# A change to a kernel

A Trainium2 kernel in raw Bass. Each change is traced through the code before it is run; then its result is given, and at the end why.

## The inputs

From the reference program:

~~~python
kernel_name = 'mk_perceiver_d1_seqx_r4_5be24a'
~~~

The reference program's inputs, by name, type and shape:

~~~text
x: float32 [4, 256, 256]
ctx_1024: float32 [4, 4096, 256]
L0_xattn_Wq: float32 [256, 256]
L0_xattn_bq: float32 [256]
L0_xattn_Wk: float32 [256, 256]
L0_xattn_bk: float32 [256]
L0_xattn_Wv: float32 [256, 256]
L0_xattn_bv: float32 [256]
L0_xattn_Wo: float32 [256, 256]
L0_xattn_bo: float32 [256]
L0_attn_c_attn_w: float32 [256, 768]
L0_attn_c_attn_b: float32 [768]
L0_attn_c_proj_w: float32 [256, 256]
L0_attn_c_proj_b: float32 [256]
L0_ffn_phi_w: float32 [2048, 256]
L0_ffn_phi_b: float32 [2048]
L0_ffn_expert_w: float32 [64, 256, 256]
L0_ffn_expert_b: float32 [64, 256]
~~~

## The kernel

This version passes the check below. Parts that the changes do not touch are left out, as marked.

~~~python
import math
import struct
from contextlib import ExitStack
from dataclasses import dataclass
import concourse.bass as bass
from concourse import mybir
P = 128
B, S, D = 4, 256, 256
NCTX = 4096
TT = B * S // P
QT = S // P
DH = D // P
# ... lines 13 to 38 left out
def at_least(eng, sem, value):
    if not isinstance(value, int) or value > 0:
        eng.wait_ge(sem, value)
@dataclass
class Carried:
    bank: list
# ... lines 45 to 66 left out
def carried_tensors(nc, st, bank, front, back, first, phib, wide, turned):
    def right(name, shape, dt=F32):
        return st.enter_context(nc.sbuf_tensor(name, shape, dt, side="right"))
# ... lines 70 to 73 left out
    return Carried(bank=bank, wide=wide, sem={n: st.enter_context(nc.semaphore(n)) for n in SIGNALS}, front=front, back=back, first=first, phib=phib,
# ... lines 75 to 82 left out
def heads_of(rows):
    return slice((rows % DH) * HPH, (rows % DH + 1) * HPH)
# ... lines 85 to 91 left out
def store_parts(sp, kept, qk_dram, parts, s):
    rows, _ = qk_stage(s)
    sp.wait_ge(kept.sem["low_g"], s + 1)
    sp.dma_start(qk_dram[rows, s // 4].rearrange("r p t -> p r t"), parts).then_inc(kept.sem[f"parts_out{s % 2}"], 16)
def stack_rows(sp, kept, qk_dram, q_rows, k_rows, s):
    rows, _ = qk_stage(s)
    sp.wait_ge(kept.sem[f"parts_out{s % 2}"], 16 * (s // 2 + 1))
    to = q_rows if rows < DH else k_rows
    first = 0
    for count in range(NPART, 0, -1):
        slots = slice(NPART - count, NPART) if rows < DH else slice(0, count)
        sp.dma_start(to[first * HD:(first + count) * HD, heads_of(rows), :],
                     qk_dram[rows, s // 4, slots].rearrange("r (i h) t -> (r i) h t", i=HD)).then_inc(kept.sem[f"rows_in{s}"], 16)
        first += count
def focus_factor(dve, nc, kept, ident):
    left = LOG_FOCUS
    extra = slice(ROWS, ROWS + NPART)
    for r in range(NPART):
# ... lines 110 to 112 left out
        unit = ident[extra, ROWS + r:ROWS + r + 1]
        if r:
            dve.wait_ge(kept.sem["focus_v"], r)
            nc.vector.scalar_tensor_tensor(out=kept.focus[extra, :], in0=unit, scalar=part, in1=kept.focus[extra, :],
                                           op0=ALU.mult, op1=ALU.add).then_inc(kept.sem["focus_v"], 1)
# ... lines 118 to 123 left out
def key_focus(dve, nc, kept, k_rows, half):
# ... lines 125 to 128 left out
    for h, region in enumerate((slice(0, first), slice(first, second), slice(second, S))):
        keys = k_rows[extra, h, :].rearrange("p (b s) -> p b s", s=S)[:, :, region]
        nc.vector.tensor_scalar(keys, keys, kept.focus[extra, 0:1], None, ALU.add).then_inc(kept.sem["frows_v"], 1)
# ... lines 132 to 148 left out
def cross_attention(nc, x_sb, x_stats, x_mv, ident, kept, x_rows, ctx, ctx_turned, w_qk_rows, b_rows, Wv, Wo, bo,
# ... lines 150 to 152 left out
    SL = phi_b.shape[0]
    PIECE = SL // 2
    PIECE_AT, PIECE_EVERY = NCH + 3, 5
    RING = 3
    with ExitStack() as st:
        def sb(name, shape, dt=F32):
            return st.enter_context(nc.sbuf_tensor(name, shape, dt))
        def sem(name):
            return st.enter_context(nc.semaphore(name))
# ... lines 162 to 202 left out
        bank = kept.bank
        pT, pS, pE, pO = bank[0:2], bank[2:4], bank[4:6], bank[6:8]
# ... lines 205 to 245 left out
        def _(sp):
            chunks = ctx.rearrange("b s d -> (b s) d").rearrange("(n p j) d -> n p (j d)", p=P, j=J)
            def load(m):
                at_least(sp, split_g, m - SLOTS + 1)
                sp.dma_start(ctx_in_sb[:, m % SLOTS, :], chunks[m]).then_inc(ctx_in[m % SLOTS], 16)
            def load_turned(n):
                at_least(sp, ctxTlo_g, n - SLOTS + 1)
# ... lines 253 to 293 left out
        def _(pool):
            nc.gpsimd.memset(ident[:], 0.0).then_inc(ident_ok, 1)
            nc.gpsimd.memset(power[:], -0.5).then_inc(ident_ok, 1)
            pool.wait_ge(ident_ok, 1)
            nc.gpsimd.affine_select(out=ident[:], in_=ident[:], compare_op=ALU.not_equal, fill=1.0, base=0,
# ... lines 299 to 322 left out
            for n in range(NCH, B * NCH):
# ... lines 324 to 327 left out
                if b == 1 and c < B:
# ... lines 329 to 331 left out
                    nc.gpsimd.tensor_tensor(x_sb[:, tiles, :], x_sb[:, tiles, :], bo_all.unsqueeze(1).broadcast_to([P, QT, D]),
                                            ALU.add).then_inc(xbo_g, 1)
# ... lines 334 to 339 left out
            def projection_bias(first, end):
                pool.wait_ge(h_v, TT + end)
                nc.gpsimd.tensor_tensor(x_sb[:, first:end, :], x_sb[:, first:end, :],
                                        kept.b_proj[:].unsqueeze(1).broadcast_to([P, end - first, D]), ALU.add).then_inc(xbo_g, 1)
# ... lines 344 to 362 left out
        def _(pe):
            def queries(b):
                for d in range(DH):
                    at_least(pe, scores_v, QT * NCH * b - (DH - 1 - d))
# ... lines 367 to 370 left out
            def transpose_h(b, to):
                pe.wait_ge(h_v, QT * (b + 1))
                for c in range(DH):
                    for q in range(QT):
                        last = nc.tensor.transpose(to[:, c * S + q * P:c * S + (q + 1) * P], h_nat[:, QT * b + q, c * P:(c + 1) * P], ident[:])
                last.then_inc(h1T_mm, 1)
            def score(b, c):
                n = NCH * b + c
                pe.wait_ge(ctxTlo_g, n + 1)
                for q in range(QT):
                    at_least(pe, scores_v, 2 * n + q - 1)
# ... lines 382 to 388 left out
            def transpose_probs(b, c):
                m = NCH * b + c
                to = probs_banks(c)
                for q in range(QT):
                    pe.wait_ge(exp_a, 2 * m + q + 1)
                    at_least(pe, probsTlo_v, 2 * m + q - 3)
                    for j in range(J):
                        last = nc.tensor.transpose(to[q][:, j * P:(j + 1) * P],
                                                   probs[:, c % 2, q, j * P:(j + 1) * P], ident[:])
                    last.then_inc(probsT_mm, 1)
            def mix(b, c):
# ... lines 400 to 402 left out
                for q in range(QT):
# ... lines 404 to 408 left out
                    for j in range(J):
                        cols = slice(j * P, (j + 1) * P)
                        nc.tensor.matmul(pO[q][:], pT_hi[:, c % 2, q, cols], ctx_both[:, m % RING, j, :, :].rearrange("p k d -> p (k d)"),
                                         start=c == 0 and j == 0, stop=c == NCH - 1 and j == J - 1, skip_group_check=True)
                        last = nc.tensor.matmul(pO[q][:, 0:D], pT_lo[:, c % 2, q, cols], ctx_both[:, m % RING, j, 0, :], start=False,
                                                stop=c == NCH - 1 and j == J - 1, skip_group_check=True)
                last.then_inc(pv_mm, 1)
            def transpose_attended(e, to):
                pe.wait_ge(att_v, QT * (e + 1))
                for c in range(DH):
                    for q in range(QT):
                        last = nc.tensor.transpose(to[:, c * S + q * P:c * S + (q + 1) * P], att[:, q, c * P:(c + 1) * P], ident[:])
                last.then_inc(attT_mm, 1)
            def product(e, to):
                pe.wait_ge(attT_a, e + 1)
                for q in range(QT):
                    rows = slice(e * S + q * P, e * S + (q + 1) * P)
                    for c in range(DH):
                        nc.tensor.matmul(to[:, q * D:(q + 1) * D], h1T[:, c, rows], woT[:, c, :], start=c == 0, stop=False)
# ... lines 428 to 431 left out
            def product_of_norm(e, to):
                for q in range(QT):
                    rows = slice(e * S + q * P, e * S + (q + 1) * P)
                    for c in range(DH):
                        nc.tensor.matmul(to[:, q * D:(q + 1) * D], h1T[:, c, rows], woT[:, c, :], start=q == 0 and c == 0, stop=False,
# ... lines 437 to 444 left out
            def transpose_second(e, to):
                pe.wait_ge(h_v, TT + QT * (e + 1))
                for c in range(DH):
                    for q in range(QT):
                        last = nc.tensor.transpose(to[:, c * S + q * P:c * S + (q + 1) * P],
                                                   h2[:, QT * (e % 2) + q, c * P:(c + 1) * P], ident[:])
                last.then_inc(h2T_mm, 1)
            def project_qk(s):
                rows, tokens_of = qk_stage(s)
                pe.wait_ge(h2T_a, 2)
                pe.wait_ge(wq_a, WQ_A)
                at_least(pe, rest_v, s - 1)
                for c in range(DH):
                    last = nc.tensor.matmul(pS[s % 2][:], kept.w_qkv[:, c, rows * P:(rows + 1) * P], h2T[:, c, tokens_of],
# ... lines 459 to 499 left out
            for c in range(NCH):
# ... lines 501 to 504 left out
                if c == 0:
                    pe.wait_ge(wvo_in, 48)
                    for a in range(DH):
                        for j in range(DH):
                            last = nc.tensor.transpose(pO[1][:, a * D + j * P:a * D + (j + 1) * P],
                                                       w_nat["o"][:, j, a * P:(a + 1) * P], ident[:])
# ... lines 511 to 551 left out
        def _(act):
            def load_phi(k):
                at_least(act, phi_out, 16 * k)
                cols = slice(k % 2 * PIECE, (k % 2 + 1) * PIECE)
                nc.scalar.dma_start(phi_piece[:, 0, :], phi_turned[:, k * PIECE:(k + 1) * PIECE]).then_inc(phi_in, 16)
                nc.scalar.dma_start(phi_piece[:, 1, :], phi_turned[0:1, cols].broadcast_to([P, PIECE])).then_inc(phi_in, 16)
# ... lines 558 to 564 left out
            def first_turned(b, frm):
                act.wait_ge(h1T_mm, b + 1)
                nc.scalar.copy(h1T[:, :, tokens(b)], split_halves(frm[:])).then_inc(h1T_a, 1)
# ... lines 568 to 571 left out
            def ctx_turned_high(n):
                at_least(act, scores_mm, 2 * (n - RING + 1))
                act.wait_ge(ctxT_in[n % SLOTS], arrivals(n))
                nc.scalar.copy(ctxT_hi[:, n % RING, :, :], turned_in[:, n % SLOTS, :, :]).then_inc(ctxThi_a, 1)
            def ctx_high(m):
                at_least(act, pv_mm, m - RING + 1)
                act.wait_ge(ctx_in[m % SLOTS], arrivals(m))
                nc.scalar.copy(ctx_both[:, m % RING, :, 0, :], by_tile(m)).then_inc(ctxhi_a, 1)
# ... lines 580 to 590 left out
            def probs_high(b, c):
                m = NCH * b + c
                for q in range(QT):
                    act.wait_ge(probsT_mm, 2 * m + q + 1)
                    nc.scalar.copy(pT_hi[:, c % 2, q, :], probs_banks(c)[q][:]).then_inc(probsThi_a, 1)
            def attended_turned(e, frm):
                act.wait_ge(attT_mm, e + 1)
                at_least(act, prod_mm, e)
                nc.scalar.copy(attT[:], split_halves(frm[:])).then_inc(attT_a, 1)
            def second_turned(e, frm):
                act.wait_ge(h2T_mm, e + 1)
                nc.scalar.copy(h2T[:, :, tokens(e)], split_halves(frm[:])).then_inc(h2T_a, 1)
            def reorder_weights(a):
                for rows in range(2 * DH):
                    cols = slice(rows * P, (rows + 1) * P)
                    nc.scalar.activation(kept.w_qkv[:, a, cols].rearrange("p (i h) -> p i h", i=HD),
                                         w_by_head[:, a, cols].rearrange("p (h i) -> p i h", i=HD), ACT.Identity,
                                         scale=ATT_SCALE if rows < DH else 1.0).then_inc(wq_a, 1)
            def high_part(s):
                rows, _ = qk_stage(s)
# ... lines 611 to 614 left out
                nc.scalar.activation(parts(s)[:, part_slot(s, 0), :], pS[s % 2][:], ACT.Identity, bias=kept.b_qk[:, rows:rows + 1]).then_inc(high_a, 1)
            def middle_part(s):
                act.wait_ge(rest_v, s + 1)
                nc.scalar.copy(parts(s)[:, part_slot(s, 1), :], rest(s)).then_inc(middle_a, 1)
# ... lines 619 to 646 left out
            nc.scalar.copy(w_qk, pO[0][:].rearrange("p (a d) -> p a d", a=DH)).then_inc(weights_a, 1)
# ... lines 648 to 652 left out
            for c in range(NCH):
# ... lines 654 to 656 left out
                if c == 0:
                    act.wait_ge(weights_mm, WOT_MM)
                    nc.scalar.copy(woT[:], pO[1][:].rearrange("p (a d) -> p a d", a=DH)).then_inc(weights_a, 1)
                if c == 1:
                    act.wait_ge(weights_mm, W2_MM)
                    nc.scalar.copy(w2[:], pO[1][:].rearrange("p (a d) -> p a d", a=DH)).then_inc(weights_a, 1)
# ... lines 663 to 687 left out
        def _(dve):
# ... lines 689 to 691 left out
            def first_statistics(first, end):
# ... lines 693 to 696 left out
                nc.vector.tensor_scalar(ve[:, first:end], mv[:, first:end, 1], LN_EPS, None, ALU.add).then_inc(ve_v, 1)
# ... lines 698 to 704 left out
            def query_bias(b):
                tiles = slice(QT * b, QT * (b + 1))
                at_least(dve, qsum_v, b)
# ... lines 708 to 710 left out
            def add_constant(first, end):
                dve.wait_ge(qsum_v, end // QT)
                nc.vector.tensor_scalar(qbk[:, first:end], qbk[:, first:end], small[:, DH:DH + 1], None, ALU.add).then_inc(qbk_v, 1)
            def queries_low(b):
                for d in range(DH):
                    dve.wait_ge(qkhi_a, DH * b + d + 1)
                    nc.vector.scalar_tensor_tensor(out=qk_lo[:, d, :], in0=pS[d][:, 0:S], scalar=small[:, d:d + 1],
                                                   in1=qk_hi[:, d, :].bitcast(F32), op0=ALU.add, op1=ALU.subtract).then_inc(qklo_v, 1)
            def scores_out(b, c):
                n = NCH * b + c
                for q in range(QT):
                    dve.wait_ge(scores_mm, 2 * n + q + 1)
                    at_least(dve, exp_a, 2 * n + q + 1 - QT * NCH)
                    nc.vector.tensor_scalar(scores[q][:, c * CH:(c + 1) * CH], pS[q][:], qbk[:, b * QT + q:b * QT + q + 1], None,
                                            ALU.add, ALU.max,
# ... lines 726 to 742 left out
            def normalise(b):
                dve.wait_ge(rinv_v, b + 1)
                dve.wait_ge(pv_mm, NCH * (b + 1))
                at_least(dve, attT_mm, b)
                for q in range(QT):
                    nc.vector.tensor_scalar(att[:, q, :], pO[q][:, 0:D], rinv[:, q:q + 1], None, ALU.mult).then_inc(half_v, 1)
                for q in range(QT):
                    dve.wait_ge(half_v, QT * b + q + 1)
                    nc.vector.scalar_tensor_tensor(out=att[:, q, :], in0=pO[q][:, D:2 * D], scalar=rinv[:, q:q + 1], in1=att[:, q, :],
                                                   op0=ALU.mult, op1=ALU.add).then_inc(att_v, 1)
            def add_product(e, frm):
                dve.wait_ge(prod_mm, e + 1)
                dve.wait_ge(xbo_g, B)
                for q in range(QT):
                    t = QT * e + q
                    nc.vector.tensor_tensor(x_sb[:, t, :], frm[:, q * D:(q + 1) * D], x_sb[:, t, :], ALU.add).then_inc(xadd_v, 1)
            def second_statistics(e):
# ... lines 760 to 767 left out
                nc.vector.tensor_scalar(ve2[:, QT * e:QT * (e + 1)], x_mv[:, QT * e:QT * (e + 1), 1], LN_EPS, None, ALU.add).then_inc(ve_v, 1)
            def second_norm(e):
                dve.wait_ge(rstd_g, 2 + e + 1)
                at_least(dve, h2T_mm, e - 1)
# ... lines 772 to 775 left out
            def rest_of(s):
                rows, _ = qk_stage(s)
                dve.wait_ge(high_a, s + 1)
                at_least(dve, low_g, s - 1)
                nc.vector.scalar_tensor_tensor(out=rest(s), in0=pS[s % 2][:], scalar=kept.b_qk[:, rows:rows + 1],
                                               in1=parts(s)[:, part_slot(s, 0), :], op0=ALU.add, op1=ALU.subtract).then_inc(rest_v, 1)
# ... lines 782 to 816 left out
            for c in range(NCH):
# ... lines 818 to 822 left out
                if c == 2:
                    dve.wait_ge(weights_mm, BO_MM)
                    nc.vector.tensor_tensor(bo_all, pO[1][:, 0:D], bo_all, ALU.add).then_inc(small_v, 1)
# ... lines 826 to 845 left out
            for c in range(NCH):
# ... lines 847 to 849 left out
                if c == 0:
                    focus_factor(dve, nc, kept, ident)
# ... lines 852 to 864 left out
def self_attention(nc, x_sb, x_stats, x_mv, x_ve, x_rstd, ident, kept, more, qk_dram, phi_dram):
# ... lines 866 to 869 left out
    with ExitStack() as st:
        def sb(name, shape, dt=F32):
            return st.enter_context(nc.sbuf_tensor(name, shape, dt))
        def sem(name):
            return st.enter_context(nc.semaphore(name))
# ... lines 875 to 889 left out
        bank = kept.bank
        psS, psX, psT, psO = bank[0:3], bank[3], bank[4:7], bank[7]
# ... lines 892 to 930 left out
        def _(pool):
            nc.gpsimd.memset(causal[:], 0.0).then_inc(const_g, 1)
            nc.gpsimd.tensor_copy(ident_bf[:], ident[:]).then_inc(consts_g, 1)
# ... lines 934 to 964 left out
            for i in range(GROUPS):
# ... lines 966 to 972 left out
                if i == 5:
                    pool.wait_ge(h_v, TT + QT * B)
                    nc.gpsimd.tensor_tensor(x_sb[:, QT * LAST:TT, :], x_sb[:, QT * LAST:TT, :],
                                            b_proj[:].unsqueeze(1).broadcast_to([P, QT, D]), ALU.add).then_inc(xb_g, 1)
# ... lines 977 to 988 left out
        def _(pe):
            def project_qk(s):
                rows, tokens = qk_stage(s)
                for c in range(DH):
                    last = nc.tensor.matmul(psX[:], w_qkv[:, c, rows * P:(rows + 1) * P], hT[:, c, tokens],
                                            start=c == 0, stop=c == 1)
                last.then_inc(qk_mm, 1)
            def project_v(s):
                for t in range(2):
                    for c in range(DH):
                        last = nc.tensor.matmul(bank[V_BANK[s]][:, t * D:(t + 1) * D],
# ... lines 1000 to 1002 left out
            def transpose_attended():
                pe.wait_ge(att_v, QT * B)
                for c in range(DH):
                    for q in range(QT):
                        last = nc.tensor.transpose(psT[0][:, c * S + q * P:c * S + (q + 1) * P], kept.att[:, q, c * P:(c + 1) * P], ident[:])
                last.then_inc(attT_mm, 1)
            def product_of_norm():
                for q in range(QT):
                    for c in range(DH):
                        nc.tensor.matmul(psT[2][:, q * D:(q + 1) * D], h1T[:, c, (QT * LAST + q) * P:(QT * LAST + q + 1) * P],
                                         kept.woT[:, c, :], start=q == 0 and c == 0, stop=False, skip_group_check=True)
            def product_of_attended():
                pe.wait_ge(attT_a, B)
                for q in range(QT):
                    for c in range(DH):
                        last = nc.tensor.matmul(psT[2][:, q * D:(q + 1) * D], kept.attT[:, c, q * P:(q + 1) * P], kept.w2[:, c, :],
                                                start=False, stop=c == DH - 1, skip_group_check=True)
                last.then_inc(prod_mm, 1)
            def transpose_second():
                pe.wait_ge(h_v, TT + QT * B)
                for c in range(DH):
                    for q in range(QT):
                        last = nc.tensor.transpose(psX[:, c * S + q * P:c * S + (q + 1) * P],
                                                   kept.h2[:, QT * (LAST % 2) + q, c * P:(c + 1) * P], ident[:])
                last.then_inc(h2T_mm, 1)
            def score(G, part):
                g = G % NG
                to = psS[part]
                at_least(pe, exp_a, 2 * GH * (G - 1) + HEADS_DONE[part] if G else 0)
# ... lines 1032 to 1046 left out
            def transpose(G):
                g = G % NG
                pe.wait_ge(norm_g, 2 * G + 2)
                at_least(pe, pT_a, G)
                at_least(pe, pT_v, 2 * G)
                for h in range(GH):
                    to = psT[h // 2][:, (h % 2) * S:(h % 2 + 1) * S]
                    nc.tensor.transpose(to[:, 0:P], eA[:, g, h, :], ident[:])
                    last = nc.tensor.transpose(to[:, P:S], eB[:, g, h, 0:P], ident[:])
                    if h % 2:
                        last.then_inc(t_mm, 1)
                for h in range(GH):
                    last = nc.tensor.transpose(psT[2][:, h * P:(h + 1) * P], eB[:, g, h, P:S], ident[:])
                last.then_inc(t_mm, 1)
            def mix(G):
                b, g = G // NG, G % NG
                half = g // 2
                if g % 2 == 0:
                    pe.wait_ge(vpad_g, 8 * b + 4 * half + 4)
                    at_least(pe, o_a, DH * b + half)
# ... lines 1067 to 1083 left out
            def transpose_normed(b):
                pe.wait_ge(xh_v, QT * (b + 1))
                for c in range(DH):
                    for q in range(QT):
                        last = nc.tensor.transpose(psS[b][:, c * S + q * P:c * S + (q + 1) * P],
                                                   h_nat[:, QT * b + q, c * P:(c + 1) * P], ident[:])
# ... lines 1090 to 1153 left out
        def _(act):
            def high_part(s):
                rows, _ = qk_stage(s)
                act.wait_ge(qk_mm, s + 1)
                nc.scalar.activation(parts[:, s - 4, part_slot(s, 0), :], psX[:], ACT.Identity, bias=b_qk[:, rows:rows + 1]).then_inc(high_a, 1)
            def middle_part(s):
                act.wait_ge(rest_v, s + 1)
                nc.scalar.copy(parts[:, s - 4, part_slot(s, 1), :], rest[:, s - 4, :]).then_inc(middle_a, 1)
# ... lines 1162 to 1177 left out
            def transposed(G):
                act.wait_ge(t_mm, 3 * G + 1)
                nc.scalar.copy(pT[:, G % 2, 0, :], psT[0][:]).then_inc(pT_a, 1)
            def output(b, half):
                act.wait_ge(av_mm, NG * b + (half + 1) * NG // 2)
                nc.scalar.copy(oT[:, half, b * S:(b + 1) * S], psO[:, half * S:(half + 1) * S]).then_inc(o_a, 1)
            act.wait_ge(attT_mm, B)
            nc.scalar.copy(kept.attT[:], split_halves(psT[0][:])).then_inc(attT_a, 1)
# ... lines 1186 to 1190 left out
            for i in range(GROUPS):
# ... lines 1192 to 1194 left out
                if i + 2 < GROUPS:
                    exps(i + 2, 1)
                    if i == 0:
                        act.wait_ge(h2T_mm, B)
                        nc.scalar.copy(hT[:, :, LAST * S:B * S], split_halves(psX[:])).then_inc(h2T_a, 1)
# ... lines 1200 to 1209 left out
                if i >= GROUPS - 2:
                    b = i - GROUPS + 2
                    act.wait_ge(xhT_mm, b + 1)
                    nc.scalar.copy(hT[:, :, b * S:(b + 1) * S], split_halves(psS[b][:])).then_inc(xhT_a, 1)
            output(LAST, 1)
        @block.vector
        def _(dve):
            def rest_of(s):
                rows, _ = qk_stage(s)
                dve.wait_ge(high_a, s + 1)
                nc.vector.scalar_tensor_tensor(out=rest[:, s - 4, :], in0=psX[:], scalar=b_qk[:, rows:rows + 1],
                                               in1=parts[:, s - 4, part_slot(s, 0), :], op0=ALU.add, op1=ALU.subtract).then_inc(rest_v, 1)
# ... lines 1222 to 1233 left out
            def transposed(G):
                for r in range(1, 3):
                    dve.wait_ge(t_mm, 3 * G + r + 1)
                    nc.vector.tensor_copy(pT[:, G % 2, r, :], psT[r][:]).then_inc(pT_v, 1)
            def values(s):
                dve.wait_ge(v_mm, s + 1)
                nc.vector.tensor_tensor(v_all[:, 2 * s:2 * s + 2, :], bank[V_BANK[s]][:].rearrange("p (t d) -> p t d", t=2),
                                        b_v[:].unsqueeze(1).broadcast_to([P, 2, D]), ALU.add).then_inc(values_v, 1)
            def last_attended():
                for q in range(QT):
                    nc.vector.tensor_scalar(kept.att[:, q, :], bank[6 + q][:, 0:D], kept.rinv[:, q:q + 1], None, ALU.mult).then_inc(half_v, 1)
                for q in range(QT):
                    dve.wait_ge(half_v, q + 1)
                    nc.vector.scalar_tensor_tensor(out=kept.att[:, q, :], in0=bank[6 + q][:, D:2 * D], scalar=kept.rinv[:, q:q + 1],
                                                   in1=kept.att[:, q, :], op0=ALU.mult, op1=ALU.add).then_inc(att_v, 1)
            def last_sums():
                tiles = range(QT * LAST, TT)
                dve.wait_ge(prod_mm, B)
                for q, t in enumerate(tiles):
                    nc.vector.tensor_tensor(x_sb[:, t, :], psT[2][:, q * D:(q + 1) * D], x_sb[:, t, :], ALU.add).then_inc(xadd_v, 1)
# ... lines 1254 to 1260 left out
                nc.vector.tensor_scalar(ve[:], x_mv[:, QT * LAST:TT, 1], LN_EPS, None, ALU.add).then_inc(ve_v, 1)
# ... lines 1262 to 1316 left out
def add_projection(dve, nc, kept, x_sb, b):
    rows = x_sb[:, QT * b:QT * (b + 1), :]
    dve.wait_ge(kept.sem["out_mm"], b + 1)
    nc.vector.tensor_tensor(rows, kept.bank[3][:].rearrange("p (q d) -> p q d", q=QT), rows, ALU.add).then_inc(kept.sem["out_v"], 1)
    dve.wait_ge(kept.sem["out_v"], b + 1)
def output_statistics(dve, nc, x_sb, x_stats, x_mv, x_ve, b, stats_v, mv_v, ve_v, done):
# ... lines 1323 to 1329 left out
    nc.vector.tensor_scalar(x_ve[:, tiles.start:tiles.stop], x_mv[:, tiles.start:tiles.stop, 1], LN_EPS, None, ALU.add).then_inc(ve_v, 1)
def soft_moe(nc, x_sb, x_stats, x_mv, x_ve, x_rstd, ident, kept, disp, highs, y_hi, y_lo, expert_w, expert_b, out):
    NE, HID = expert_w.shape[0], expert_w.shape[2]
    SL = disp[0].shape[1]
    NS = SL // NE
    ST = SL // P
    EPT = P // NS
    LB = SL // 512
    WS = 3
# ... lines 1339 to 1348 left out
    with ExitStack() as st:
        def sb(name, shape, dt=F32):
            return st.enter_context(nc.sbuf_tensor(name, shape, dt))
        def sem(name):
            return st.enter_context(nc.semaphore(name))
        with nc.sbuf_tensor("comb_lo", [P, TT, SL], F32R) as comb_lo:
            pass
        comb = sb("comb", [P, TT, SL])
        with nc.sbuf_tensor("xc_hi", [P, SL], F32R) as xc_hi:
            pass
        xc = sb("xc", [P, 2 * KEPT_PAIRS, D])
        xh = sb("xh", [P, 2, D])
        xhT = sb("xhT", [P, 2, DH, P])
# ... lines 1362 to 1371 left out
        dinv = sb("dinv", [P, LB, EB])
        cneg = sb("cneg", [P, TT, NS])
        csum = sb("csum3", [P, TT, NS])
        cinv = sb("cinv", [P, TT, NS])
        hT = kept.h2T
        h_nat = kept.wide[:].rearrange("p (t d) -> p t d", t=TT)
        phiT = kept.front[:].rearrange("p (c s) -> p c s", c=DH)
        w_more = kept.back[:].rearrange("p (k s) -> p k s", k=WS - 1)
        mixed = phiT[:].rearrange("p a s -> p (a s)").rearrange("p (k d) -> p k d", k=ST)
        w_exp = [a.rearrange("p (n c h) -> p n c h", n=EPT, c=DH)
                 for a in (w_more[:, 0, :], w_more[:, 1, :], hT[:].rearrange("p a t -> p (a t)"))]
        first_hi, wide_hi, front_hi = highs
# ... lines 1384 to 1390 stand in the diff
        def psX(s):
            return bank[(4 + s // 2) % 8][:, (s % 2) * D:(s % 2 + 1) * D]
        w_in, eb_in = [sem(f"w3_in{k}") for k in range(WS)], sem("eb_in")
        rstd_g, h_v, xst_v, xmv_v, xve_v = sem("rstd3_g"), sem("h3_v"), sem("xst3_v"), sem("xmv3_v"), sem("xve3_v")
        x_one_g, dsub_g = kept.sem["x_one_g"], sem("dsub_g")
        pro_mm, pro_v, pro_a = sem("pro3_mm"), sem("pro3_v"), sem("pro3_a")
        L_mm, L_a = sem("L_mm"), sem("L_a")
        dmax_v, dsub_v, dexp_a, dsum_v, dinv_v, dmul_g = (sem(n) for n in ("dmax_v", "dsub_v", "dexp_a", "dsum_v", "dinv_v", "dmul_g"))
        cneg_v, cslot_a, csub_g, cexp_a, csum_v, cinv_v, cmul_g = (sem(n) for n in (
            "cneg_v", "cslot_a", "csub_g", "cexp_a", "csum3_v", "cinv_v", "cmul_g"))
        cT_mm, cT_a, cTlo_v = sem("cT_mm"), sem("cT_a"), sem("cTlo_v")
        yhi_a, ylo_g = sem("yhi_a"), sem("ylo_g")
        xs_mm, clip_v, stat_v, srstd_g, shift_a, tanh_a = (sem(n) for n in (
            "xs_mm", "clip_v", "stat_v", "srstd_g", "shift_a", "tanh_a"))
        xT_mm, xT_a, e_mm, mixed_v = sem("xT_mm"), sem("xT_a"), sem("e_mm"), sem("mixed_v")
        y_mm, y_v, out_done = sem("y_mm"), sem("y_v"), sem("out_done")
        PS_TURN = bank[6:8]
# ... lines 1408 to 1417 left out
            if on_pool(u):
                eng.wait_ge(L_a, u + 1)
            else:
                subtracted(eng, u)
        def by_slot(a):
            return a.rearrange("p (n s) -> p s n", s=NS)
        def unit(u):
            return u // LB, slice(u % LB * 512, (u % LB + 1) * 512)
        def centred(s):
            return xc[:, s, :] if s < 2 * KEPT_PAIRS else disp[0][:, (s - 2 * KEPT_PAIRS) * D:(s - 2 * KEPT_PAIRS + 1) * D]
        def turned_at(s):
# ... lines 1429 to 1434 stand in the diff
        @block.sync
        def _(sp):
            experts = expert_w.rearrange("(k n) (c p) h -> k p n c h", n=EPT, p=P)
            def load(k):
                sp.dma_start(w_exp[k % WS], experts[k]).then_inc(w_in[k % WS], 16)
            for k in range(WS - 1):
                load(k)
            sp.wait_ge(L_mm, LB * TT)
            for j in range(EPT):
                sp.dma_start(mixed[j * NS:(j + 1) * NS, :, :],
                             expert_b.rearrange("(k n) h -> n k h", n=EPT)[j:j + 1].broadcast_to([NS, ST, HID])).then_inc(eb_in, 16)
            load(WS - 1)
            for k in range(WS, ST):
                sp.wait_ge(e_mm, k - WS + 1)
                load(k)
            rows = out.rearrange("b (q p) d -> (b q) p d", p=P)
            for t in range(TT):
                sp.wait_ge(y_v, t + 1)
                sp.dma_start(rows[t], x_sb[:, t, :]).then_inc(out_done, 16)
            sp.wait_ge(out_done, 16 * TT)
        @block.gpsimd
        def _(pool):
# ... lines 1457 to 1460 left out
            def divide_dispatch(u):
                t, cols = unit(u)
                pool.wait_ge(dinv_v, u + 1)
                part = by_expert(disp[t][:, cols])
                nc.gpsimd.tensor_tensor(part, part, dinv[:, u % LB, :].unsqueeze(2).broadcast_to([P, EB, NS]),
                                        ALU.mult).then_inc(dmul_g, 1)
            def subtract_combine(c, first=0, end=LB):
                pool.wait_ge(cneg_v, c + 1)
                for k in range(first, end):
                    part = by_expert(comb[:, c, k * 512:(k + 1) * 512])
                    nc.gpsimd.tensor_tensor(part, part, cneg[:, c, :].unsqueeze(1).broadcast_to([P, EB, NS]),
                                            ALU.add).then_inc(csub_g, 1)
# ... lines 1473 to 1483 left out
            def dispatch_subtract(u):
                t, cols = unit(u)
                pool.wait_ge(dmax_v, u + 1)
                nc.gpsimd.tensor_tensor(by_expert(disp[t][:, cols]), by_expert(comb[:, t, cols]),
# ... lines 1488 to 1510 left out
            def outputs_low(s):
                pool.wait_ge(yhi_a, s + 1)
                nc.gpsimd.tensor_tensor(y_lo[:, s, :], mixed[:, s, :], y_hi[:, s, :].bitcast(F32), ALU.subtract).then_inc(ylo_g, 1)
# ... lines 1514 to 1520 left out
        def _(pe):
            def transpose_h(s):
                pe.wait_ge(h_v, 4)
                for t in range(4):
                    last = nc.tensor.transpose(PS_TURN[s][:, t * P:(t + 1) * P], h_nat[:, 4 + t, s * P:(s + 1) * P], ident[:])
                last.then_inc(pro_mm, 1)
            def logit(u):
                t, cols = unit(u)
                if u >= LB:
                    evicted(pe, u - LB)
                for c in range(DH):
                    last = nc.tensor.matmul(psL[u % 4][:], hT[:, c, t * P:(t + 1) * P], phiT[:, c, cols],
                                            start=c == 0, stop=c == DH - 1)
                last.then_inc(L_mm, 1)
            def early_inputs(t, s):
                pe.wait_ge(dmul_g, LB * t + s // 4 + 1)
                return nc.tensor.matmul(psX(s), disp[t][:, s * P:(s + 1) * P], h_nat[:, t, :],
                                        start=t == 0 and s % 2 == 0, stop=t == TT - 1, skip_group_check=True)
            def slot_inputs(s, first, end):
                for t in range(first, end):
                    pe.wait_ge(dmul_g, LB * t + s // 4 + 1)
                    last = nc.tensor.matmul(psX(s), disp[t][:, s * P:(s + 1) * P], h_nat[:, t, :],
                                            start=t == 0 and s % 2 == 0, stop=t == TT - 1, skip_group_check=True)
                if end == TT:
                    last.then_inc(xs_mm, 1)
# ... lines 1546 to 1561 stand in the diff
                pe.wait_ge(w_in[s % WS], 16 * (s // WS + 1))
                at_least(pe, mixed_v, s - 1)
                for n in range(EPT):
                    rows = slice(n * NS, (n + 1) * NS)
                    for c in range(DH):
                        last = nc.tensor.matmul(psE[s % 2][rows, 0:HID], xhT[:, s % 2, c, rows], w_exp[s % WS][:, n, c, :],
                                                start=c == 0, stop=c == 1)
                last.then_inc(e_mm, 1)
            def mix(t, first, end):
                for s in range(first, end):
                    pe.wait_ge(ylo_g, s + 1)
                    cols = slice(s * P, (s + 1) * P)
                    nc.tensor.matmul(psY[t], comb_hi[t][:, cols], y_hi[:, s, :], start=s == 0 and (t >= TT // 2 or t % 2 == 0),
                                     stop=False, skip_group_check=True)
                    nc.tensor.matmul(psY[t], comb_hi[t][:, cols], y_lo[:, s, :], start=False, stop=False, skip_group_check=True)
                    last = nc.tensor.matmul(psY[t], comb_lo[:, t, cols], y_hi[:, s, :], start=False, stop=s == ST - 1,
                                            skip_group_check=True)
                return last
            for u in range(NU):
                if u == 3:
                    pe.wait_ge(kept.sem["out_v"], B)
# ... lines 1583 to 1595 left out
            for s in range(EARLY - 2, EARLY):
                early_inputs(TT - 2, s)
            for s in range(EARLY, EARLY + 4):
                evicted(pe, NU - LB + (s - EARLY) // 2)
                slot_inputs(s, 0, TT - 1)
            for s in range(EARLY):
                last = early_inputs(TT - 1, s)
            last.then_inc(xs_mm, EARLY)
            for s in range(EARLY, EARLY + 4):
                slot_inputs(s, TT - 1, TT)
            evicted(pe, NU - 2)
            evicted(pe, NU - 1)
# ... lines 1608 to 1615 stand in the diff
                    pe.wait_ge(clip_v, EARLY + 4)
                if turn is not None:
                    transpose_combine(turn[0], turn[1], turn[1] + 2)
                if 1 <= s <= 2:
                    pe.wait_ge(clip_v, 2 * s + 4)
                if s:
                    experts(s - 1)
                if s < 2:
                    slot_inputs(EARLY + 6 + s, 0, TT)
                for t in range(TT // 2):
                    first, end = mixed_until(t, s - 1), mixed_until(t, s)
                    if first == 0 and end > 0:
                        pe.wait_ge(clip_v, 14 if t < 2 else ST)
                        pe.wait_ge(cTlo_v, LB * (t + 1))
                    if end > first:
                        mix(t, first, end)
                    if t == 0 and turn is not None and turn[2] > turn[1] + 2:
                        transpose_combine(turn[0], turn[1] + 2, turn[2])
            experts(ST - 1)
            for t in range(TT // 2):
# ... lines 1636 to 1643 left out
            pe.wait_ge(cTlo_v, LB * (TT // 2 + 1))
# ... lines 1645 to 1648 left out
            for t in range(TT // 2 + 1, TT):
                pe.wait_ge(cTlo_v, LB * (t + 1))
                mix(t, 0, ST).then_inc(y_mm, 1)
        @block.scalar
        def _(act):
            def logits_out(u):
                t, cols = unit(u)
                act.wait_ge(L_mm, u + 1)
                nc.scalar.copy(comb[:, t, cols], psL[u % 4][:]).then_inc(L_a, 1)
            def dispatch_exp(u):
                t, cols = unit(u)
                subtracted(act, u)
                nc.scalar.activation(disp[t][:, cols], disp[t][:, cols], ACT.Exp).then_inc(dexp_a, 1)
            def slot_exp(i):
                c, p = i // NS, i % NS
                act.wait_ge(cneg_v, c + 1)
                column = by_slot(comb[:, c, :])[:, p, :]
                nc.scalar.activation(column, column, ACT.Exp, bias=cneg[:, c, p:p + 1],
                                     accum_out=csum[:, c, p:p + 1]).then_inc(cslot_a, 1)
            def combine_exp(c):
                act.wait_ge(csub_g, LB * (c - SLOTWISE + 1))
                nc.scalar.activation(comb[:, c, :], comb[:, c, :], ACT.Exp).then_inc(cexp_a, 1)
# ... lines 1671 to 1677 stand in the diff
            logits_out(0)
            logits_out(1)
            slot = 0
# ... lines 1681 to 1687 stand in the diff
                    logits_out(v + 2)
                if v >= FIRST_SLOTS:
                    for _ in range(PER_STEP):
                        slot_exp(slot)
                        slot += 1
            def input_tanh(s):
                q = s // 2
                if s % 2 == 0:
                    act.wait_ge(srstd_g, q + 1)
                    nc.scalar.activation(sneg[:, q, :], srstd[:, q, :], ACT.Identity, scale=-1.0).then_inc(shift_a, 1)
                    act.wait_ge(shift_a, 3 * q + 1)
# ... lines 1699 to 1701 left out
                at_least(act, xT_mm, s - 1)
                nc.scalar.activation(xh[:, s % 2, :], centred(s), ACT.Tanh, bias=snmr[:, q, s % 2:s % 2 + 1],
                                     scale=srstd[:, q, s % 2:s % 2 + 1]).then_inc(tanh_a, 1)
            while slot < SLOTWISE * NS:
                slot_exp(slot)
                slot += 1
            combine_exp(SLOTWISE)
            combine_exp(SLOTWISE + 1)
            input_tanh(0)
            for s in range(ST):
                if s + 1 < ST:
# ... lines 1713 to 1719 stand in the diff
                    act.wait_ge(xs_mm, ST)
                if s >= 2:
                    outputs_high(s - 2)
                if s in (8, 10):
                    combine_exp(SLOTWISE + s // 2 - 2)
            outputs_high(ST - 2)
            outputs_high(ST - 1)
            combine_out(TT - 2, 0, LB)
            act.wait_ge(ylo_g, ST)
            combine_out(TT - 1, 0, LB)
        @block.vector
        def _(dve):
# ... lines 1732 to 1735 left out
            nc.vector.tensor_scalar(rest_rows[:], ident[:, 0:1], -1.0, 1.0, ALU.mult, ALU.add).then_inc(pro_v, 1)
# ... lines 1737 to 1739 left out
            def dispatch_max(u):
                t, cols = unit(u)
# ... lines 1742 to 1744 left out
                nc.vector.reduce_max(dmax[:, u % LB, :], by_expert(comb[:, t, cols]), axis=AX.X).then_inc(dmax_v, 1)
            def dispatch_subtract(u):
                t, cols = unit(u)
                dve.wait_ge(dmax_v, u + 1)
                nc.vector.tensor_tensor(by_expert(disp[t][:, cols]), by_expert(psL[u % 4][:]),
                                        dmax[:, u % LB, :].unsqueeze(2).broadcast_to([P, EB, NS]), ALU.subtract).then_inc(dsub_v, 1)
            def dispatch_sum(u):
                t, cols = unit(u)
                dve.wait_ge(dexp_a, u + 1)
                at_least(dve, dinv_v, u - LB + 1)
                nc.vector.reduce_sum(dsum[:, u % LB, :], by_expert(disp[t][:, cols]), axis=AX.X).then_inc(dsum_v, 1)
            def dispatch_invert(u):
                dve.wait_ge(dsum_v, u + 1)
                at_least(dve, dmul_g, u - LB + 1)
# ... lines 1759 to 1762 left out
            def combine_invert(c):
                if c < SLOTWISE:
                    dve.wait_ge(cslot_a, NS * (c + 1))
                else:
                    dve.wait_ge(cexp_a, c - SLOTWISE + 1)
                    nc.vector.reduce_sum(csum[:, c, :], by_slot(comb[:, c, :]), axis=AX.X).then_inc(csum_v, 1)
                    dve.wait_ge(csum_v, c - SLOTWISE + 1)
                nc.vector.reciprocal(cinv[:, c, :], csum[:, c, :]).then_inc(cinv_v, 1)
            dispatch_max(0)
            for v in range(NU + 1):
                if v < NU and not on_pool(v):
# ... lines 1774 to 1783 stand in the diff
                                            ALU.mult, ALU.add).then_inc(pro_v, 1)
                if v:
                    dispatch_sum(v - 1)
                    dispatch_invert(v - 1)
                if v in (4, 11, 18, 25, 28, 31):
                    combine_max((v - 4) // 7 if v < 28 else v // 3 - 5)
                if v in (16, 24):
                    combine_invert(v // 8 - 2)
            def input_statistics(q):
                dve.wait_ge(xs_mm, 2 * q + 2)
                for s in (2 * q, 2 * q + 1):
                    nc.vector.tensor_scalar(centred(s), psX(s), LOW, HIGH, ALU.max, ALU.min).then_inc(clip_v, 1)
                for s in (2 * q, 2 * q + 1):
                    dve.wait_ge(clip_v, s + 1)
                    at_least(dve, stat_v, 5 * q)
                    nc.vector.bn_stats(sstats[:, s % 2, :], centred(s)).then_inc(stat_v, 1)
                for s in (2 * q, 2 * q + 1):
                    dve.wait_ge(stat_v, 5 * q + 1 + s % 2)
                    nc.vector.bn_aggr(smv[:, q, s % 2, :], sstats[:, s % 2, :]).then_inc(stat_v, 1)
                dve.wait_ge(stat_v, 5 * q + 4)
                nc.vector.tensor_scalar(sve[:, q, :], smv[:, q, :, 1], LN_EPS, None, ALU.add).then_inc(stat_v, 1)
            def outputs(s):
                dve.wait_ge(e_mm, s + 1)
                nc.vector.tensor_tensor(mixed[:, s, :], psE[s % 2][:, 0:HID], mixed[:, s, :], ALU.add).then_inc(mixed_v, 1)
            def combine_low(c, first, end):
# ... lines 1809 to 1815 stand in the diff
            combine_invert(2)
            for q in range(5):
                input_statistics(q)
            combine_invert(3)
            input_statistics(5)
            dve.wait_ge(eb_in, 16 * EPT)
            for s in range(ST):
                turn = turned_at(s)
                if turn is not None:
                    combine_low(turn[0], turn[1], turn[1] + 2)
                if s:
# ... lines 1827 to 1836 left out
            for t in range(TT):
                dve.wait_ge(y_mm, t + 1)
                nc.vector.tensor_tensor(x_sb[:, t, :], psY[t][:, 0:HID], x_sb[:, t, :], ALU.add).then_inc(y_v, 1)
def perceiver_block(nc, x_rows, ctx, ctx_turned, w_qk_rows, b_rows, Wv, Wo, bo, c_attn_w, c_attn_b, c_proj_w, c_proj_b,
                    phi_turned, phi_b, expert_w, expert_b, out):
    SL = phi_b.shape[0]
    with ExitStack() as st:
        x_sb = st.enter_context(nc.sbuf_tensor("x_sb", [P, TT, D], F32))
# ... lines 1845 to 1848 left out
        ident = st.enter_context(nc.sbuf_tensor("ident", [P, P], F32))
        with nc.sbuf_tensor("front_hi", [P, DH, SL], F32R, side="right") as front_hi:
# ... lines 1851 to 1854 left out
        with nc.sbuf_tensor("wide_hi", [P, SL], F32R, side="right") as wide_hi:
# ... lines 1856 to 1858 left out
        with nc.sbuf_tensor("first_hi", [P, 4, SL], F32R) as first_hi, nc.sbuf_tensor("y_hi", [P, SL // P, D], F32R) as y_hi, \
                nc.sbuf_tensor("y_lo", [P, SL // P, D], F32R) as y_lo:
            pass
        first = st.enter_context(nc.sbuf_tensor("first", [P, 2 * SL], F32))
        bank = [st.enter_context(nc.psum_tensor(f"ps{i}", [P, 512], F32)) for i in range(8)]
        qk_dram = nc.dram_tensor("qk_parts_dram", (2 * DH, 2, NPART, P, HALF), BF16).ap()
        phi_dram = nc.dram_tensor("phi_less_dram", (P, DH * SL), F32).ap()
        with ExitStack() as until_moe:
            kept = carried_tensors(nc, until_moe, bank, front, back, first, phib, wide, turned)
            cross_attention(nc, x_sb, x_stats, x_mv, ident, kept, x_rows, ctx, ctx_turned, w_qk_rows, b_rows, Wv, Wo, bo,
                            c_attn_w, c_attn_b, c_proj_w, c_proj_b, phi_turned, phi_b, qk_dram, phi_dram)
            more = st.enter_context(nc.sbuf_tensor("more", [P, TT - 2, SL], F32))
            self_attention(nc, x_sb, x_stats, x_mv, x_ve, x_rstd, ident, kept, more, qk_dram, phi_dram)
        disp = [first[:, t * SL:(t + 1) * SL] for t in range(2)] + [more[:, t, :] for t in range(TT - 2)]
        soft_moe(nc, x_sb, x_stats, x_mv, x_ve, x_rstd, ident, kept, disp, (first_hi, wide_hi, front_hi), y_hi, y_lo, expert_w, expert_b, out)
# ... lines 1874 to 1894 left out
~~~

## The check

Each version is built for the chip and then run in the instruction-level simulator with its race detector on. The run must end, and the outputs must be finite and agree with the reference within bounds. A version can fail by a data race, a semaphore race, a deadlock, NaN or inf, wrong values, a read of memory that it has not written, or a refusal by the build. The simulator fills memory that was never written with NaN and refuses most reads of bytes that still belong to an earlier tile.

## Change 1, to the kernel above

~~~diff
--- before.py
+++ after.py
@@ -1384,7 +1384,7 @@
         comb_hi = [first_hi[:, 1, :], first_hi[:, 2, :], first_hi[:, 3, :], wide_hi[:], xc_hi[:], front_hi[:, 0, :], first_hi[:, 0, :],
                    front_hi[:, 1, :]]
         bank = kept.bank
-        psL, psT, psE, psC = bank[0:4], bank[4:6], bank[6:8], bank[0:2]
+        psL, psT, psE, psC = bank[0:4], bank[4], bank[6:8], (bank[0], bank[1], bank[5])
         psY = [bank[2 + t // 2][:, t % 2 * HID:(t % 2 + 1) * HID] for t in range(TT // 2)] + [
             bank[t][:, 0:HID] for t in range(TT // 2, TT)]
         Y_FROM = (6, 7, 8, 9)
@@ -1429,6 +1429,8 @@
             if 4 <= s < 8:
                 return s - 4, 0, LB
             return (s // 2 - 2, s % 2 * 2, s % 2 * 2 + 2) if 12 <= s else None
+        def turn_bank(c, k):
+            return psC[(LB * c + k) % 3 if c < TT - 2 else k % 2]
         def mixed_until(t, s):
             return max(0, min(4 * (s - Y_FROM[t] + 1), s - 2))
         block = st.enter_context(nc.Block())
@@ -1546,16 +1548,16 @@
             def transpose_combine(c, first, end):
                 for k in range(first, end):
                     pe.wait_ge(cmul_g, LB * c + k + 1)
-                    at_least(pe, cTlo_v, LB * c + k - 1)
+                    at_least(pe, cTlo_v, LB * c + k - (2 if c < TT - 2 else 1))
                     for j in range(4):
-                        last = nc.tensor.transpose(psC[k % 2][:, j * P:(j + 1) * P],
+                        last = nc.tensor.transpose(turn_bank(c, k)[:, j * P:(j + 1) * P],
                                                    comb[:, c, (4 * k + j) * P:(4 * k + j + 1) * P], ident[:])
                     last.then_inc(cT_mm, 1)
             def transpose_inputs(s):
                 pe.wait_ge(tanh_a, s + 1)
-                at_least(pe, xT_a, s - 1)
+                at_least(pe, xT_a, s)
                 for c in range(DH):
-                    last = nc.tensor.transpose(psT[s % 2][:, c * P:(c + 1) * P], xh[:, s % 2, c * P:(c + 1) * P], ident[:])
+                    last = nc.tensor.transpose(psT[:, c * P:(c + 1) * P], xh[:, s % 2, c * P:(c + 1) * P], ident[:])
                 last.then_inc(xT_mm, 1)
             def experts(s):
                 pe.wait_ge(xT_a, s + 1)
@@ -1608,8 +1610,8 @@
             slot_inputs(EARLY + 4, 0, TT)
             slot_inputs(EARLY + 5, 0, TT)
             for s in range(ST):
-                if s < 2:
-                    pe.wait_ge(clip_v, 2 * s + 2)
+                if s == 0:
+                    pe.wait_ge(clip_v, 2)
                 transpose_inputs(s)
                 turn = turned_at(s)
                 if s == 4:
@@ -1671,7 +1673,7 @@
             def combine_out(c, first, end):
                 for k in range(first, end):
                     act.wait_ge(cT_mm, LB * c + k + 1)
-                    nc.scalar.copy(comb_hi[c][:, k * 512:(k + 1) * 512], psC[k % 2][:]).then_inc(cT_a, 1)
+                    nc.scalar.copy(comb_hi[c][:, k * 512:(k + 1) * 512], turn_bank(c, k)[:]).then_inc(cT_a, 1)
             def outputs_high(s):
                 act.wait_ge(mixed_v, s + 1)
                 nc.scalar.copy(y_hi[:, s, :], mixed[:, s, :]).then_inc(yhi_a, 1)
@@ -1681,7 +1683,7 @@
             for v in range(NU + 1):
                 if v:
                     dispatch_exp(v - 1)
-                if v == LB + 1:
+                if v == LB:
                     act.wait_ge(pro_mm, 2)
                     nc.scalar.copy(hT[:, 1, HALF:2 * HALF], PS_TURN[1][:]).then_inc(pro_a, 1)
                 if v + 2 < NU:
@@ -1713,7 +1715,7 @@
                     input_tanh(s + 1)
                 act.wait_ge(xT_mm, s + 1)
                 at_least(act, e_mm, s - 1)
-                nc.scalar.copy(xhT[:, s % 2, :, :].rearrange("p c s -> p (c s)"), psT[s % 2][:, 0:DH * P]).then_inc(xT_a, 1)
+                nc.scalar.copy(xhT[:, s % 2, :, :].rearrange("p c s -> p (c s)"), psT[:, 0:DH * P]).then_inc(xT_a, 1)
                 if turned_at(s) is not None:
                     combine_out(*turned_at(s))
                 if s == 2:
@@ -1774,10 +1776,10 @@
                     dispatch_subtract(v)
                 if v + 1 < NU:
                     dispatch_max(v + 1)
-                if v == 2:
+                if v == 1:
                     dve.wait_ge(rstd_g, 2)
                     norm(TT - QT, TT)
-                if v == LB + 1:
+                if v == LB:
                     dve.wait_ge(pro_mm, 1)
                     dve.wait_ge(pro_v, 1)
                     nc.vector.tensor_scalar(hT[:, 0, HALF:2 * HALF], PS_TURN[0][:], rest_rows[:], ident[:, 0:1],
@@ -1809,7 +1811,7 @@
                 for k in range(first, end):
                     cols = slice(k * 512, (k + 1) * 512)
                     dve.wait_ge(cT_a, LB * c + k + 1)
-                    nc.vector.tensor_tensor(comb_lo[:, c, cols], psC[k % 2][:], comb_hi[c][:, cols].bitcast(F32),
+                    nc.vector.tensor_tensor(comb_lo[:, c, cols], turn_bank(c, k)[:], comb_hi[c][:, cols].bitcast(F32),
                                             ALU.subtract).then_inc(cTlo_v, 1)
             combine_max(TT - 2)
             combine_max(TT - 1)
~~~

### Trace

1. The hunks in order.
 - Bank map: `psT` becomes the single `bank[4]`; `psC` becomes banks 0, 1 and 5.
 - New `turn_bank(c, k)`: `psC[(LB*c+k) % 3]` for c < 6, `psC[k % 2]` for c = 6, 7.
 - `transpose_combine`: writes `turn_bank`; the `cTlo_v` wait is one lower for c < 6.
 - `transpose_inputs`: writes bank 4 on every s; the `xT_a` wait rises from s-1 to s.
 - PE loop: the `clip_v >= 4` wait at s = 1 is removed; `clip_v >= 2` at s = 0 stays.
 - `combine_out` (ACT) and `combine_low` (DVE) read `turn_bank`.
 - ACT copy of `PS_TURN[1]` into `hT[:, 1, HALF:2*HALF]` moves from v = LB+1 to v = LB.
 - ACT copy into `xhT` reads bank 4.
 - DVE `norm(TT-QT, TT)` moves from v = 2 to v = 1; the `PS_TURN[0]` op moves to v = LB.

2. Constants. TT = 8. `turned_at` uses halves 0..2 and 2..4 of k and `psL[u % 4]`, which gives LB = 4, SL = 2048, ST = 16, NU = 32. `psX(s)` is bank (4 + s//2) % 8: slots 0,1 in bank 4; 2,3 in 5; 4,5 in 6; 6,7 in 7; 8,9 in 0; 10,11 in 1; 12,13 in 2; 14,15 in 3. The wait `clip_v >= EARLY + 4` before the old banks 0 and 1 must be 12, so EARLY = 8. In the PE loop, `slot_inputs(EARLY + 6 + s)` is slots 14 and 15.

3. Bank 4 as the only `psT`. First writer s = 0: `pe.wait_ge(clip_v, 2)` covers the DVE clips of slots 0 and 1, the last readers of bank 4 as `psX`. For s = 1: `xT_a >= 1` means ACT finished copying bank 4 for s = 0. For s = 8: `xT_a >= 8`; s = 15: `xT_a >= 15`. ACT reads after `xT_mm >= s+1`. Write and read alternate strictly, with increments on the instructions themselves. Did the removed `clip_v >= 4` guard anything else? It guarded bank 5 for `transpose_inputs(1)`, which no longer writes there; `clip_v >= 2*s + 4` before `experts(0)` at s = 1 is 6 and subsumes it.

4. Can the tighter wait close a cycle? PE `transpose_inputs(s)` needs ACT's copy of step s-1. Before that copy ACT runs `input_tanh(s)` (needs `xT_mm >= s-1`), waits `xT_mm >= s`, `e_mm >= s-2`, and earlier `combine_out` of step s-2 (needs transposes PE issued at step s-2) and `outputs_high(s-4)` (needs `mixed_v >= s-3`). `experts(s-3)` is issued at PE step s-2. `tanh_a >= s+1` was already waited and ACT issues `input_tanh(s)` just before that copy, so only the waits `xT_mm >= s` and `e_mm >= s-2` are added, and both come from earlier PE steps. The chain points backward only.

5. Ring of three. Let i = 4c + k. Steps s = 4..7 turn c = 0..3, k 0..3 (i = 0..15); s = 12, 13 turn c = 4 (i = 16..19); s = 14, 15 turn c = 5 (i = 20..23). Bank index i % 3: i=0 bank 0, i=1 bank 1, i=2 bank 5, i=3 bank 0, i=16 bank 1, i=23 bank 5. The previous user of the bank is i-3; its DVE read is complete at `cTlo_v >= i-2`, which is the wait `LB*c + k - 2`. i=3 waits 1 (i=0 read); i=23 waits 21 (i=20 read). DVE's `combine_low` waits `cT_a >= i+1`, so ACT's read precedes DVE's read and both precede the next write. The three engines never share a bank at once, which the Trainium skill, PSUM — Partial Sum Buffer, requires even for read against read. The wait is looser than before, so it adds no deadlock.

6. First uses. i = 0, 1, 2 have waits of value ≤ 0, skipped by `at_least`. Bank 5 at i = 2 (s = 4): its last readers are the clips of slots 2, 3; `clip_v >= 12` at s = 4 covers banks 0, 1 and 5. No `xhT` copy reads bank 5 any more. The accumulation into `psX(2)`, `psX(3)` ended before those clips.

7. Switch to `k % 2` for c = 6. i=24 writes bank 0, waits `cTlo_v >= 23`: reads of i ≤ 22 complete. Last bank-0 user under the ring is i=21 (21 % 3 = 0). i=25 writes bank 1, waits 24; last bank-1 user is i=22. i=26 bank 0 waits 25 (i=24 read). i=31 bank 1 waits 30. DVE increments `cTlo_v` in index order. Every case is covered. The calls for c = 6, 7 lie in left-out lines.

8. Bank 5 as `psY[5]`, bank 4 as `psY[4]`. `mix(5, 0, ST)` is preceded by `pe.wait_ge(cTlo_v, LB*(t+1))` = 24, so DVE's read of i = 23 in bank 5 is complete. This is the reason the ring stops at c = 5: c = 6 and 7 stay off bank 5. `mix(4)` follows `experts(15)`, which waits `xT_a >= 16`, so ACT's last read of bank 4 is done. `mix` for t ≥ 4 has `start` at s = 0, so the bits of banks 4 and 5 are reset before accumulation. `psY[0..3]` in banks 2, 3 are untouched. PE transposes into bank 5 while ACT reads bank 4: different banks.

9. The moved ACT copy. At v = 4 ACT has issued `logits_out` 0..5 (0, 1, then v+2 for v = 0..3) and `dispatch_exp` 0..3, then waits `pro_mm >= 2`. `logits_out(6)` now comes after the wait. Deadlock needs PE's `transpose_h(1)` to depend on `L_a >= 7` or on `dexp_a >= 5`. `logit(u)` waits `evicted(u-4)`, so PE can issue logits up to u = 9 with evictions 0..5, provided the DVE-side subtracts run. The position of `transpose_h` in the `u` loop is in left-out lines 1583 to 1595.

10. The moved DVE op. At v = 4 DVE has issued `dispatch_subtract` up to 4 and `dispatch_max` up to 5, then waits `pro_mm >= 1`. With subtract 4 done, PE can pass `evicted` up to u = 4, so logits up to u = 8 at least. `dispatch_sum(3)` now follows the wait; `logit` itself does not wait on sums. `transpose_h` needs `h_v >= 4`, supplied by `norm` at v = 1, earlier than before. `dispatch_max(5)` needs logit 5, and with subtract 4 the last before the wait, `transpose_h` must sit at u ≤ 8 for no cycle; the printed lines do not fix its place. The consumer is `logit(16)`, and the `pro_v` and `pro_a` counts keep their order: the `rest_rows` increment stays first. The destination `hT[:, :, HALF:2*HALF]` holds tokens of t ≥ 4, not read by logits u < 16, and writes are guarded by `pro_mm`.

11. The moved `norm`. `dve.wait_ge(rstd_g, 2)` at v = 1 comes after `dispatch_max(2)` and before `dispatch_sum(0)`, `dispatch_invert(0)`. A cycle needs Pool's second `rstd_g` increment to sit behind `divide_dispatch(0)`, which waits `dinv_v >= 1`. Pool's order is in left-out lines. Under the old place at v = 2, `dinv_v` had reached 1, so that ordering was possible; the printed lines do not show it. The `h_v` count is unchanged and the data dependence is carried by the wait that moved with the block.

12. Operands and space. All banks are fp32 [128, 512]; shapes are unchanged, each DVE op has one PSUM tensor input, and no SBUF is added.

13. Weighing. The printed bank reassignment closes everywhere. The riskiest new access is the transpose of i = 23 into bank 5 followed by `mix(5)` into the same bank, closed by `pe.wait_ge(cTlo_v, LB * (t + 1))` at 24; next is bank 4 reuse, closed by `at_least(pe, xT_a, s)`. The remaining risk is a deadlock from the three moved blocks against PE and Pool orders that are left out; no printed line produces it. The forecast is a pass.

Verdict before the run: it passes the check (chance of passing: 77 in 100).

### Result

The version passed the check. It also gave the right result on a Trainium2 chip.

## Why change 1 passed

A near version failed with a data race:

~~~text
PsumBankConflict: PSUM bank conflict (core 0): Activation READ(ps4) and the earlier PE WRITE(ps4) both use PSUM bank 4, partitions 0-31, and nothing orders them: the earlier instruction is PE instruction #2018 and engine Activation is only synchronized with PE instructions through #2008.
Prior Instruction I-5255 :  PE Matmult out=[dt.float32@ps4_set+384:[[512, 128], [1, 128]]] in=[dt.float32@ident_set:[[128, 128], [1, 128]], dt.float32@xh_set+384:[[512, 128], [1, 128]]] start_tensor_calc=True stop_tensor_calc=True is_transpose=True tile_size=(128, 128) tile_position=(0, 0)  update:S[xT_mm]++1
[cut]
~~~

From that version to this one (the hunks that bear on the fault; 5 others are left out):

~~~diff
--- before.py
+++ after.py
@@ -1385,6 +1385,5 @@
                    front_hi[:, 1, :]]
         bank = kept.bank
-        psL, psC = bank[0:4], (*bank[0:2], *bank[6:8])
-        psT, psE = ([b[:, k * D:(k + 1) * D] for k in range(2)] for b in bank[4:6])
+        psL, psT, psE, psC = bank[0:4], bank[4], bank[6:8], (bank[0], bank[1], bank[5])
         psY = [bank[2 + t // 2][:, t % 2 * HID:(t % 2 + 1) * HID] for t in range(TT // 2)] + [
             bank[t][:, 0:HID] for t in range(TT // 2, TT)]
@@ -1550,14 +1549,14 @@
                 for k in range(first, end):
                     pe.wait_ge(cmul_g, LB * c + k + 1)
-                    at_least(pe, cTlo_v, LB * c + k + 1 - turn_ring(c))
+                    at_least(pe, cTlo_v, LB * c + k - (2 if c < TT - 2 else 1))
                     for j in range(4):
-                        last = nc.tensor.transpose(psC[k % turn_ring(c)][:, j * P:(j + 1) * P],
+                        last = nc.tensor.transpose(turn_bank(c, k)[:, j * P:(j + 1) * P],
                                                    comb[:, c, (4 * k + j) * P:(4 * k + j + 1) * P], ident[:])
                     last.then_inc(cT_mm, 1)
             def transpose_inputs(s):
                 pe.wait_ge(tanh_a, s + 1)
-                at_least(pe, xT_a, s - 1)
+                at_least(pe, xT_a, s)
                 for c in range(DH):
-                    last = nc.tensor.transpose(psT[s % 2][:, c * P:(c + 1) * P], xh[:, s % 2, c * P:(c + 1) * P], ident[:])
+                    last = nc.tensor.transpose(psT[:, c * P:(c + 1) * P], xh[:, s % 2, c * P:(c + 1) * P], ident[:])
                 last.then_inc(xT_mm, 1)
             def experts(s):
@@ -1717,5 +1716,5 @@
                 act.wait_ge(xT_mm, s + 1)
                 at_least(act, e_mm, s - 1)
-                nc.scalar.copy(xhT[:, s % 2, :, :].rearrange("p c s -> p (c s)"), psT[s % 2]).then_inc(xT_a, 1)
+                nc.scalar.copy(xhT[:, s % 2, :, :].rearrange("p c s -> p (c s)"), psT[:, 0:DH * P]).then_inc(xT_a, 1)
                 if turned_at(s) is not None:
                     combine_out(*turned_at(s))
~~~

The easiest place to break was bank 4, which now takes every `transpose_inputs`. It holds because `at_least(pe, xT_a, s)` stops PE from writing the bank for step s until ACT's copy into `xhT` for step s - 1 has completed, while ACT reads only after `xT_mm >= s + 1`. PE and ACT strictly alternate on the bank.

The near version split bank 4 into two column halves, `psT[s % 2]`, and kept `at_least(pe, xT_a, s - 1)`. That wait protects each half's bytes, not the bank. The message names a PE transpose of `xh_set` into `ps4` with `update:S[xT_mm]++1` and an Activation read of `ps4` that is not ordered with it: the write at `ps4_set+384` lies in the second half, and the only printed ACT read of that bank in `soft_moe` is the copy into `xhT`, so the copy for step s, which waits only for `xT_mm >= s + 1`, meets the transpose for step s + 1 into the other half. In the kernel before the change the same `s - 1` wait was safe because `psT` was `bank[4:6]`, two separate banks.

The rule comes from the Trainium skill, PSUM — Partial Sum Buffer: two engines on one bank × quadrant collide even at disjoint columns, so the guard goes by bank. The message agrees. The near version on a chip: not run.

The trace in hindsight. Step 3 decided it: `at_least(pe, xT_a, s)` makes write and read of bank 4 alternate, the very order the near version lacked. Steps 5 to 8 closed the three-bank ring and the later use of banks 4 and 5 as `psY`; their counts hold on recount. Steps 9, 10 and 11 rested on left-out lines (the place of `transpose_h` in the `u` loop, Pool's order around `rstd_g`); the run ended, which settles those deadlock doubts. Step 2 inferred LB = 4, ST = 16 and EARLY = 8 rather than reading them, and step 7's note that the calls for c = 6, 7 are left out holds only for PE and DVE; ACT's `combine_out(TT - 2, 0, LB)` and `combine_out(TT - 1, 0, LB)` are printed.

To carry over. When a double-buffered PSUM pair is folded into one bank, check that the writer's wait covers the reader's last access to the whole bank (distance one, not two); halves of one bank on the same partitions are not separate buffers for two engines.
